# Graph layers over 103125 edges: adjacency propagation, then edge attention, normalised

A Trainium2 kernel in raw Bass, and a series of changes to it. Each change is traced through the code, then its result is given.

The tensor, scalar and vector engines first compute a slot and an eight-value record for each of 103125 edges, and Pool scatters the records into the DRAM table `slots` in 13 groups of two halves with 31 indirect DMAs each. The sync engine waits for `landed` and `edge_done`, then loads `slots` block by block into `r3`, from which the vector engine makes one-hot tiles and the tensor engine accumulates rows of the adjacency matrix in PSUM. Three propagation layers read that matrix back, and a second pass over `slots` computes the edge attention and the messages. All five engine programs run independently. Counting semaphores, raised by DMAs, engine instructions, `nop` or `sem_inc`, order every shared buffer.

## The inputs

The reference program's inputs, by name, type and shape:

~~~text
x: float32 [3125, 128]
src: int32 [103125]
dst: int32 [103125]
edge_attr_64: float32 [103125, 64]
edge_weight: float32 [103125]
L1_gnn_W_node: float32 [128, 128]
L1_gnn_W_edge: float32 [128, 64]
L1_gnn_a: float32 [4, 96]
~~~

## The kernel

This version passes the check below. Parts that the changes do not touch are left out, as marked.

~~~python
from contextlib import ExitStack
import numpy as np
import concourse.bass as bass
from concourse import mybir
F32, BF16, I32 = mybir.dt.float32, mybir.dt.bfloat16, mybir.dt.int32
ALU, ACT = mybir.AluOpType, mybir.ActivationFunctionType
AX = mybir.AxisListType
P = 128
N, D, E, DE = 3125, 128, 103125, 64
H, HD = 4, 32
NB = -(-N // P)
NL = N - (NB - 1) * P
NP = NB * P
NT = -(-E // P)
EL = E - (NT - 1) * P
TR = 7
RW = TR * P
RF, RL = divmod(E, RW)
RR = RF + 1
TP = RR * TR
BT = 2 * NB + 1
BTP = BT + 1
HT = BTP // 2
SLOTS = P * NB * BT
REC = 8
SG = 62
SH = SG // 2
NG = NT // SG
assert NG * SG == NT and RR <= P and BT == 51 and HT == 26
LAYERS = 3
EPS = 1e-5
BANK = 512
BPB = BANK // P
RING = 5
assert NB % RING == 0
def banks_of(n):
    return [list(range(s, min(s + BPB, n))) for s in range(0, n, BPB)]
def build(nc, x, src, dst, edge_attr, edge_weight, w_node, w_edge, att, out):
    ctx = ExitStack()
    slots = nc.dram_tensor("slots", (SLOTS + P, REC), F32, kind="Internal").ap()
    adj = nc.dram_tensor("adj", (NB, P, NP), F32, kind="Internal").ap()
    with ctx:
        def sb(name, shape, dt, c=ctx):
            return c.enter_context(nc.sbuf_tensor(name, shape, dt))
        def sem(name):
            return ctx.enter_context(nc.semaphore(name))
# ... lines 47 to 82 left out
        with ExitStack() as c:
# ... lines 84 to 87 left out
            wsp = sb("wsp", [P, 2, 3, HT], BF16, c)
            wres = sb("wres", [P, 2, 2, HT], F32, c)
            arow = sb("arow", [P, NP], F32, c)
        with ExitStack() as c:
# ... lines 92 to 94 left out
        with ExitStack() as c:
# ... lines 96 to 109 left out
            msp = sb("msp", [P, 3, H], BF16, c)
            emn = sb("emn", [P, H], F32, c)
            me = sb("me", [P, BTP, H], F32, c)
            ex = sb("ex", [P, BTP, H + 1], F32, c)
            msg = sb("msg", [P, 2, BPB, D], F32, c)
            hsp = sb("hsp", [P, NB, 3, D + 2 * H], BF16, c)
        st = sb("st", [P, 4, NB], F32)
        hx = ablk[:, 0:2, :].rearrange("p r n -> p (r n)")[:, 0:NB * (D + 2 * H)].rearrange("p (b n) -> p b n", b=NB)
        bank = [ctx.enter_context(nc.psum_tensor(f"bank{i}", [P, BANK], F32)) for i in range(8)]
        names = """consts clears ld_idx ld_w ld_x zeroed ea0 ea1 first_ready base_ready ahead_bc
            ahead_ready base_ps wt_ps wt_sb eaT_ps eaT_sb se_ps se_free rec_se place_ready place_ps place_sb
            place_free rec_ready staged armed half0 half1 landed need_ready edge_done
            r3a r3b r3_free0 r3_free1 oh_ready oh_used0 row_ps row_free row_sb diag_ps row_add adj_out
            a0 a1 a2 a3 a4 a_used0 a_used1 a_used2 a_used3 a_used4 stage_sb stage_free lay_ps lay_sb lay_T cur_sb
            x1_ready x1T_ps x1T_sb h_ps h_sb h_split
            r6_in r6_free s6_ready tr_ps tr_sb at_ps at_sb atT_ps z_sb zT_ps zs_sb v_ps m_sb emn_sb mg_ps arg_sb ex_sb
            hg_ps msg_sb msg_used num_free y_sb outs rs_var rs_std""".split()
        s = {n: sem(n) for n in names}
        e_rows = lambda t: t[0:RF * RW].rearrange("(r w) -> r w", w=RW)
        e_rest = lambda t: t[RF * RW:E].rearrange("(r w) -> r w", r=1)
        block = ctx.enter_context(nc.Block())
        @block.sync
        def _(sp):
            sp.wait_ge(s["clears"], 4)
            for a, t in ((src_i, src), (dst_i, dst)):
                sp.dma_start(a[0:RF, :], e_rows(t)).then_inc(s["ld_idx"], 16)
                sp.dma_start(a[RF:RF + 1, 0:RL], e_rest(t)).then_inc(s["ld_idx"], 16)
            for h in range(H):
                sp.dma_start(acat[h * HD:(h + 1) * HD, :, h], att[h, :].rearrange("(k d) -> d k", k=3),
                             allow_slow_non_contiguous=True).then_inc(s["ld_w"], 16)
            sp.dma_start(wn[:, :], w_node).then_inc(s["ld_w"], 16)
            for k in range(2):
                sp.dma_start(we2[:, k, :], w_edge).then_inc(s["ld_w"], 16)
            def load_attr(g, buf, tiles=SH, last=0):
                view = edge_attr[bass.ds(g * (SG * P), SG * P), :] if not last else None
                if view is not None:
                    view = view.rearrange("(k u p) d -> k p u d", k=2, p=P)
                    for k in range(2):
                        sp.dma_start(ea[:, buf, :, k, :], view[k]).then_inc(s[f"ea{buf}"], 16)
                else:
                    e0 = g * SG * P
                    sp.dma_start(ea[:, buf, :, 0, :], edge_attr[e0:e0 + SH * P, :].rearrange("(u p) d -> p u d", p=P))\
                        .then_inc(s[f"ea{buf}"], 16)
                    e0 += SH * P
                    sp.dma_start(ea[:, buf, 0:SH - 1, 1, :],
                                 edge_attr[e0:e0 + (SH - 1) * P, :].rearrange("(u p) d -> p u d", p=P))\
                        .then_inc(s[f"ea{buf}"], 16)
                    e0 += (SH - 1) * P
                    sp.dma_start(ea[0:EL, buf, SH - 1, 1, :], edge_attr[e0:E, :]).then_inc(s[f"ea{buf}"], 16)
            load_attr(0, 0)
            load_attr(1, 1)
            sp.wait_ge(s["consts"], 9)
            sp.dma_start(w_r[0:RF, :], e_rows(edge_weight)).then_inc(s["ld_x"], 16)
            sp.dma_start(w_r[RF:RF + 1, 0:RL], e_rest(edge_weight)).then_inc(s["ld_x"], 16)
            sp.dma_start(xs[:, 0:NB - 1, :], x[0:(NB - 1) * P, :].rearrange("(b p) d -> p b d", p=P))\
                .then_inc(s["ld_x"], 16)
            sp.dma_start(xs[0:NL, NB - 1, :], x[(NB - 1) * P:N, :]).then_inc(s["ld_x"], 16)
            sp.dma_start(slots[0:SLOTS, :].rearrange("(p j t) f -> p j (t f)", p=P, j=NB),
                         zrec[:, :].rearrange("p (o n) -> p o n", o=1).broadcast_to([P, NB, BT * REC]))\
                .then_inc(s["zeroed"], 16)
            sp.dma_start(slots[SLOTS:SLOTS + P, :], zrec[:, 0:REC]).then_inc(s["zeroed"], 16)
            with sp.Fori(1, NG // 2) as g2:
                for buf in range(2):
                    sp.wait_ge(s["eaT_ps"], (g2 * 2 + (buf - 1)) * -(-SH // BPB))
                    load_attr(g2 * 2 + buf, buf)
            sp.wait_ge(s["eaT_ps"], (NG - 2) * -(-SH // BPB))
            load_attr(NG - 1, 0, last=1)
            sp.wait_ge(s["landed"], 2 * NG + 2)
            sp.wait_ge(s["edge_done"], 2)
            all_slots = slots[0:SLOTS, :].rearrange("(p t) f -> p (t f)", p=P)
            with sp.Fori(0, NB) as j:
                for c in range(2):
                    sp.wait_ge(s[f"r3_free{c}"], j)
                    n = HT if c == 0 else HT - 1
                    sp.dma_start(r3[:, c, 0:n, :].rearrange("p t f -> p (t f)"),
                                 all_slots[:, bass.ds(j * (BT * REC) + c * HT * REC, n * REC)])\
                        .then_inc(s["r3a" if c == 0 else "r3b"], 16)
            sp.wait_ge(s["adj_out"], 16 * NB)
            with sp.Fori(0, LAYERS * NB // RING) as r:
                for u in range(RING):
# ... lines 190 to 193 left out
            with sp.Fori(0, NB) as j:
                sp.wait_ge(s["r6_free"], j)
                sp.dma_start(r6[:, 0:BT, :].rearrange("p t f -> p (t f)"),
                             all_slots[:, bass.ds(j * (BT * REC), BT * REC)]).then_inc(s["r6_in"], 16)
            sp.wait_ge(s["y_sb"], 1)
            sp.dma_start(out[0:(NB - 1) * P, :].rearrange("(b p) d -> p b d", p=P), cur[:, 0:NB - 1, :])\
                .then_inc(s["outs"], 16)
            sp.dma_start(out[(NB - 1) * P:N, :], cur[0:NL, NB - 1, :]).then_inc(s["outs"], 16)
            sp.wait_ge(s["outs"], 32)
        @block.gpsimd
        def _(pool):
            pool.memset(src_i[:, :], -1).then_inc(s["clears"], 1)
            pool.memset(dst_i[:, :], NP - 1).then_inc(s["clears"], 1)
            pool.memset(acat[:, :, :], 0.0).then_inc(s["clears"], 1)
            pool.memset(zrec[:, :], 0.0).then_inc(s["clears"], 1)
            c = s["consts"]
            pool.memset(w_r[:, :], 0.0).then_inc(c, 1)
            pool.memset(ident[:, :], 0.0).then_inc(c, 1)
            pool.memset(identb[:, :], 0.0).then_inc(c, 1)
            pool.memset(ones[:, :], 1.0).then_inc(c, 1)
            pool.memset(upper[:, :], 1.0).then_inc(c, 1)
            pool.memset(xs[:, NB - 1, :], 0.0).then_inc(c, 1)
            pool.memset(trash[:, 1:2], 1.0).then_inc(c, 1)
            pool.memset(zerob[:, :], 0.0).then_inc(c, 1)
            pool.memset(rec[:, :, 3:4], 0.0).then_inc(c, 1)
            pool.wait_ge(c, 9)
            pool.affine_select(out=ident[:, :], in_=ident[:, :], compare_op=ALU.not_equal, fill=1.0, base=0,
                               pattern=[[-1, P]], channel_multiplier=1).then_inc(c, 1)
            pool.affine_select(out=identb[:, :], in_=identb[:, :], compare_op=ALU.not_equal, fill=1.0, base=0,
                               pattern=[[-1, P]], channel_multiplier=1).then_inc(c, 1)
            pool.affine_select(out=upper[:, :], in_=upper[:, :], compare_op=ALU.is_ge, fill=0.0, base=-1,
                               pattern=[[1, P]], channel_multiplier=-1).then_inc(c, 1)
            pool.affine_select(out=trash[:, 1:2], in_=trash[:, 1:2], compare_op=ALU.is_ge, fill=0.0, base=EL - 1,
                               pattern=[[0, 1]], channel_multiplier=-1).then_inc(c, 1)
            pool.iota(trash[:, 0:1], pattern=[[0, 1]], base=SLOTS, channel_multiplier=1,
                      allow_small_or_imprecise_dtypes=True).then_inc(c, 1)
            pool.iota(iota_n[:, :], pattern=[[1, P]], base=1, channel_multiplier=0,
                      allow_small_or_imprecise_dtypes=True).then_inc(c, 1)
            pool.iota(iota_nt[:, :, :], pattern=[[1, P], [0, BTP]], base=1, channel_multiplier=0,
                      allow_small_or_imprecise_dtypes=True).then_inc(c, 1)
            pool.wait_ge(s["zeroed"], 32)
            pool.wait_ge(s["rec_ready"], 1)
            pool.wait_ge(s["rec_se"], NG)
            with pool.Fori(0, NG) as g:
                for k in range(2):
                    half = s[f"half{k}"]
                    pool.wait_ge(half, g * (16 * SH))
                    pool.sem_inc(s["landed"], 1)
                    pool.tensor_copy(st_rec[:, k, :, :], rec[:, bass.ds(g * SG + k * SH, SH), :]).then_inc(s["staged"], 1)
                    pool.tensor_copy(st_slot[:, k, :], slot_i[:, bass.ds(g * SG + k * SH, SH)]).then_inc(s["staged"], 1)
                    pool.wait_ge(s["staged"], g * 4 + (2 * k + 2))
                    pool.sem_inc(s["armed"], 1)
                    for u in range(SH):
                        pool.indirect_dma_start(
                            out=slots, out_offset=bass.IndirectOffsetOnAxis(ap=st_slot[:, k, u:u + 1], axis=0),
                            in_=st_rec[:, k, u, :], in_offset=None).then_inc(half, 16)
            for k in range(2):
                pool.wait_ge(s[f"half{k}"], NG * 16 * SH)
                pool.sem_inc(s["landed"], 1)
        @block.tensor
        def _(pe):
            pe.wait_ge(s["consts"], 16)
            pe.wait_ge(s["ld_w"], 16 * (H + 3))
            pe.transpose(bank[0][:, 0:D], wn[:, :], ident[:, :])
            pe.matmul(bank[1][:, 0:2 * H], wn[:, :], acat[:, 0:2, :].rearrange("p k h -> p (k h)"),
                      start=True, stop=True)
            pe.matmul(bank[2][:, 0:H], we2[:, :, :].rearrange("p k d -> p (k d)"), acat[:, 2, :],
                      start=True, stop=True).then_inc(s["wt_ps"], 1)
            pe.wait_ge(s["first_ready"], 1)
            pe.matmul(bank[3][:, 0:P], ones[:, :], diag[:, :], start=True, stop=True).then_inc(s["ahead_bc"], 1)
            pe.wait_ge(s["ahead_ready"], 1)
            pe.matmul(bank[4][:, 0:NB], ahead[:, :], lasts[:, :], start=True, stop=True).then_inc(s["base_ps"], 1)
            pe.wait_ge(s["wt_sb"], 1)
            chunks = [list(range(u, min(u + BPB, SH))) for u in range(0, SH, BPB)]
            NC = len(chunks)
            def group(g, buf, load_count):
                pe.wait_ge(s[f"ea{buf}"], load_count)
                for ci in range(NC + 1):
                    if ci < NC:
                        r = ci % 2
                        pe.wait_ge(s["eaT_sb"], g * NC + (ci - 1) if ci else g * NC - 0)
                        for k, u in enumerate(chunks[ci]):
                            m = pe.transpose(bank[5 + r][:, k * P:(k + 1) * P],
                                             ea[:, buf, u, :, :].rearrange("p k d -> p (k d)"), ident[:, :])
                        m.then_inc(s["eaT_ps"], 1)
                    if ci >= 1:
                        if ci == 1:
                            pe.wait_ge(s["rec_se"], g)
                        pe.wait_ge(s["eaT_sb"], g * NC + ci)
                        for k, u in enumerate(chunks[ci - 1]):
                            m = pe.matmul(bank[7][:, u * 2 * H:(u + 1) * 2 * H],
                                          eaT[:, (ci - 1) % 2, k * P:(k + 1) * P], wedge[:, :], start=True, stop=True)
                m.then_inc(s["se_ps"], 1)
            with pe.Fori(0, NG // 2) as g2:
                for buf in range(2):
                    group(g2 * 2 + buf, buf, (g2 + 1) * 32)
            group(NG - 1, 0, NG // 2 * 32 + 48)
            pe.wait_ge(s["place_ready"], 1)
            for n in range(4 * TR):
                f, b = n // TR, n % TR
                if n >= 2:
                    pe.wait_ge(s["place_sb"], n - 1)
                a = (rank, w_r, src1, dst1)[f]
                pe.transpose(bank[n % 2][:, 0:P], a[:, b * P:(b + 1) * P], ident[:, :]).then_inc(s["place_ps"], 1)
            groups = banks_of(NB)
            with pe.Fori(0, NB) as j:
                for i in range(NB):
                    if i % BPB == 0:
                        pe.wait_ge(s["row_free"], j * len(groups) + i // BPB)
                    n = 0
                    for t in (2 * i, 2 * i + 1):
                        c, u = divmod(t, HT)
                        if u == 0:
                            pe.wait_ge(s["oh_ready"], j * 2 + (c + 1))
                        for k in range(3):
                            m = pe.matmul(bank[i // BPB][:, i % BPB * P:(i % BPB + 1) * P], oh_d[:, c, :, u],
                                          oh_w[:, c, k, :, u], start=(n == 0), stop=(n == 5))
                            n += 1
                    if i == groups[i // BPB][-1]:
                        m.then_inc(s["row_ps"], 1)
                    elif 2 * i + 1 == HT - 1:
                        m.then_inc(s["oh_used0"], 1)
                pe.wait_ge(s["row_add"], j)
                for k in range(3):
                    m = pe.matmul(bank[7][:, 0:P], oh_d[:, 1, :, BT - 1 - HT], oh_w[:, 1, k, :, BT - 1 - HT],
                                  start=(k == 0), stop=(k == 2))
                m.then_inc(s["diag_ps"], 1)
            with pe.Fori(0, LAYERS) as l:
                pe.wait_ge(s["row_sb"], NB * len(groups))
                pe.wait_ge(s["cur_sb"], l * len(groups) + 1)
                for g, bs in enumerate(groups):
                    pe.matmul(bank[g][:, 0:len(bs) * P], zerob[:, 0:P], zerob[:, 0:len(bs) * P], start=True, stop=False)
                with pe.Fori(0, NB // RING) as r:
                    for u in range(RING):
                        pe.wait_ge(s[f"a{u}"], (l * (NB // RING) + r + 1) * 16)
                        pe.wait_ge(s["stage_sb"], l * NB + r * RING + (u + 1))
                        for g, bs in enumerate(groups):
# ... lines 331 to 347 left out
            W = D + 2 * H
# ... lines 349 to 359 left out
            NQ = BTP // BPB
            with pe.Fori(0, NB) as j:
                pe.wait_ge(s["num_free"], j)
                pe.wait_ge(s["s6_ready"], j + 1)
                for n in range(2 * NQ):
                    q, k = divmod(n, 2)
                    if n >= 4:
                        pe.wait_ge(s["tr_sb"], j * (2 * NQ) + (n - 3))
                    for v in range(BPB):
                        t = BPB * q + v
# ... lines 370 to 375 left out
                for t in range(BT):
                    if t % BPB == 0:
                        pe.wait_ge(s["tr_sb"], j * (2 * NQ) + (2 * (t // BPB) + 2))
                    o = bank[4 + t // 40][:, t % 40 * 3 * H:(t % 40 + 1) * 3 * H]
                    hs = hsp[:, t // 2, :, :] if t < BT - 1 else hsp[:, bass.ds(j, 1), :, :].rearrange("p o k n -> p (o k) n")
# ... lines 381 to 403 left out
                pe.wait_ge(s["ex_sb"], j + 1)
                for q in range(NQ + 1):
                    if q < NQ:
                        if q >= 2:
                            pe.wait_ge(s["msg_sb"], j * NQ + (q - 1))
                        for v in range(BPB):
                            t = BPB * q + v
                            if t < BT:
                                hs = hsp[:, t // 2, :, :] if t < BT - 1 else hsp[:, bass.ds(j, 1), :, :].rearrange("p o k n -> p (o k) n")
                                for k in range(3):
                                    m = pe.matmul(bank[3 + q % 2][:, v * P:(v + 1) * P], sT[:, t, :], hs[:, k, 0:D],
                                                  start=(k == 0), stop=(k == 2))
                        m.then_inc(s["hg_ps"], 1)
                    if q >= 1:
                        pe.wait_ge(s["msg_sb"], j * NQ + q)
                        for v in range(BPB):
                            t = BPB * (q - 1) + v
                            if t < BT:
                                pe.matmul(bank[5][:, 0:D], d6[:, t, :], msg[:, (q - 1) % 2, v, :],
                                          start=(t == 0), stop=(t == BT - 1))
                                m = pe.matmul(bank[6][:, 0:H + 1], d6[:, t, :], ex[:, t, :],
                                              start=(t == 0), stop=(t == BT - 1))
                        m.then_inc(s["msg_used"], 1)
        @block.scalar
        def _(act):
            act.wait_ge(s["wt_ps"], 1)
            act.copy(wext[:, 0:D], bank[0][:, 0:D])
            act.copy(wext[:, D:D + 2 * H], bank[1][:, 0:2 * H])
            act.mul(wedge[:, :], ones[:, 0:2 * H], 0.0)
            act.drain()
            act.copy(wedge[0:DE, 0:H], bank[2][0:DE, 0:H])
            act.copy(wedge[DE:2 * DE, H:2 * H], bank[2][DE:2 * DE, 0:H])
            act.drain()
            act.nop().then_inc(s["wt_sb"], 1)
            NC = -(-SH // BPB)
            def group(g):
                for ci in range(NC):
                    act.wait_ge(s["eaT_ps"], g * NC + (ci + 1))
                    w = (min(SH, BPB * (ci + 1)) - BPB * ci) * P
                    act.copy(eaT[:, ci % 2, 0:w], bank[5 + ci % 2][:, 0:w]).then_inc(s["eaT_sb"], 1)
                act.wait_ge(s["se_ps"], g + 1)
                act.copy(rec[:, bass.ds(g * SG, SG), H:2 * H].rearrange("p (k u) f -> p u k f", k=2),
                         bank[7][:, 0:SH * 2 * H].rearrange("p (u k f) -> p u k f", k=2, f=H)).then_inc(s["rec_se"], 1)
            with act.Fori(0, NG // 2) as g2:
                for b in range(2):
                    group(g2 * 2 + b)
            group(NG - 1)
            act.nop().then_inc(s["edge_done"], 1)
            groups = banks_of(NB)
            with act.Fori(0, NB) as j:
                act.wait_ge(s["adj_out"], j * 16)
                for g, bs in enumerate(groups):
                    act.wait_ge(s["row_ps"], j * len(groups) + (g + 1))
                    act.copy(arow[:, g * BANK:g * BANK + len(bs) * P], bank[g][:, 0:len(bs) * P])
                    act.drain()
                    act.nop().then_inc(s["row_free"], 1)
                    act.nop().then_inc(s["row_sb"], 1)
                act.wait_ge(s["row_add"], j + 1)
                act.dma_start(adj[bass.ds(j, 1), :, :].rearrange("o p n -> (o p) n"), arow[:, :])\
                    .then_inc(s["adj_out"], 16)
            with act.Fori(0, LAYERS) as l:
                act.wait_ge(s["cur_sb"], l * len(groups) + 1)
# ... lines 466 to 470 left out
                for g, bs in enumerate(groups):
                    act.wait_ge(s["lay_ps"], l * len(groups) + (g + 1))
                    act.copy(curT[:, g * BANK:g * BANK + len(bs) * P], bank[g][:, 0:len(bs) * P]).then_inc(s["lay_sb"], 1)
            act.wait_ge(s["rs_var"], 1)
            act.activation(st[:, 2, :], st[:, 1, :], ACT.Sqrt).then_inc(s["rs_std"], 1)
            for g, bs in enumerate(groups):
                act.wait_ge(s["x1T_ps"], g + 1)
                act.copy(curT[:, g * BANK:g * BANK + len(bs) * P], bank[g][:, 0:len(bs) * P]).then_inc(s["x1T_sb"], 1)
            W = D + 2 * H
# ... lines 480 to 484 left out
            NQ = BTP // BPB
            with act.Fori(0, NB) as j:
                act.wait_ge(s["num_free"], j)
                for n in range(2 * NQ):
                    q, k = divmod(n, 2)
                    act.wait_ge(s["tr_ps"], j * (2 * NQ) + (n + 1))
                    if k == 0:
                        act.copy(dT[:, BPB * q:BPB * (q + 1), :].rearrange("p t n -> p (t n)"), bank[n % 4][:, :])\
# ... lines 493 to 499 left out
                act.activation(ex[:, 0:BT, 0:H], me[:, 0:BT, :], ACT.Exp).then_inc(s["ex_sb"], 1)
            act.wait_ge(s["rs_var"], 2)
            act.activation(st[:, 2, :], st[:, 1, :], ACT.Sqrt).then_inc(s["rs_std"], 1)
        @block.vector
        def _(dve):
            def norm(dest, a, part):
# ... lines 506 to 518 left out
                dve.drain()
                dve.nop().then_inc(s["rs_var"], 1)
                dve.wait_ge(s["rs_std"], part)
                dve.reciprocal(st[:, 3, :], std)
                dve.drain()
                dve.tensor_tensor(dest, a, wide(st[:, 3, :]), ALU.mult)
                dve.drain()
            dve.wait_ge(s["ld_idx"], 64)
            dve.wait_ge(s["consts"], 16)
            dve.tensor_single_scalar(ti[:, 0, :], dst_i[:, :], 7, op=ALU.arith_shift_right)
            dve.tensor_single_scalar(ti[:, 1, :], src_i[:, :], 7, op=ALU.arith_shift_right)
# ... lines 530 to 534 left out
            dve.drain()
            dve.nop().then_inc(s["first_ready"], 1)
            dve.tensor_single_scalar(ti[:, 0, :], dst_i[:, :], P - 1, op=ALU.bitwise_and)
            dve.tensor_single_scalar(ti[:, 1, :], src_i[:, :], P - 1, op=ALU.bitwise_and)
# ... lines 539 to 547 left out
            for i in range(NB):
                dve.tensor_scalar(tmp[:, 2 + i % 2, :], tmp[:, 1, :], float(i + 1), 0.0, ALU.is_equal, ALU.add,
                                  accum_out=lasts[:, i:i + 1])
                dve.drain()
            dve.wait_ge(s["ahead_bc"], 1)
            dve.scalar_tensor_tensor(out=ahead[:, :], in0=bank[3][:, 0:P], scalar=dstb[:, RW - 1:RW], in1=upper[:, :],
                                     op0=ALU.is_equal, op1=ALU.mult)
            dve.drain()
            dve.nop().then_inc(s["ahead_ready"], 1)
            dve.wait_ge(s["base_ps"], 1)
            dve.tensor_copy(base[:, :], bank[4][:, 0:NB])
# ... lines 559 to 589 left out
            dve.scalar_tensor_tensor(out=rank[:, :], in0=rank[:, :], scalar=float(NB * BT), in1=tmp[:, 1, :],
                                     op0=ALU.mult, op1=ALU.add)
            dve.wait_ge(s["ld_x"], 64)
            dve.drain()
            dve.nop().then_inc(s["place_ready"], 1)
            for n in range(4 * TR):
                f, b = n // TR, n % TR
                o = (slot_i[:, :] if f == 0 else rec[:, :, f - 1]).rearrange("q (r b) -> q r b", b=TR)[:, :, b]
                dve.wait_ge(s["place_ps"], n + 1)
                dve.tensor_copy(o, bank[n % 2][:, 0:RR]).then_inc(s["place_sb"], 1)
            dve.drain()
            dve.tensor_copy(fix[:, 0:1], slot_i[:, NT - 1:NT])
            dve.drain()
            dve.tensor_tensor(fix[:, 1:2], fix[:, 0:1], trash[:, 0:1], ALU.subtract)
            dve.drain()
            dve.tensor_tensor(fix[:, 0:1], fix[:, 1:2], trash[:, 1:2], ALU.mult)
            dve.drain()
            dve.tensor_tensor(slot_i[:, NT - 1:NT], fix[:, 0:1], trash[:, 0:1], ALU.add)
            dve.drain()
            dve.nop().then_inc(s["rec_ready"], 1)
            dve.nop().then_inc(s["edge_done"], 1)
            dve.wait_ge(s["edge_done"], 2)
            dve.memset(r3[:, 1, HT - 1:HT, :], 0.0)
            iota_h = iota_nt[:, :, 0:HT]
            tall = lambda a: a.rearrange("p (o t) -> p o t", o=1).broadcast_to([P, P, HT])
            def one_hots(j, c):
                dve.wait_ge(s["r3a" if c == 0 else "r3b"], j * 16 + 16)
                r = r3[:, c, :, :]
                dve.tensor_copy(loc[:, c, 0, :], r[:, :, 1])
                dve.tensor_copy(loc[:, c, 1, :], r[:, :, 2])
                dve.tensor_copy(wsp[:, c, 0, :], r[:, :, 0])
                dve.drain()
                dve.tensor_tensor(wres[:, c, 0, :], r[:, :, 0], wsp[:, c, 0, :], ALU.subtract)
                dve.drain()
                dve.nop().then_inc(s[f"r3_free{c}"], 1)
                dve.tensor_copy(wsp[:, c, 1, :], wres[:, c, 0, :])
                dve.drain()
                dve.tensor_tensor(wres[:, c, 1, :], wres[:, c, 0, :], wsp[:, c, 1, :], ALU.subtract)
                dve.drain()
                dve.tensor_copy(wsp[:, c, 2, :], wres[:, c, 1, :])
                dve.wait_ge(s["oh_used0" if c == 0 else "diag_ps"], j)
                dve.tensor_tensor(oh_s[:, c, :, :], iota_h, tall(loc[:, c, 0, :]), ALU.is_equal)
                dve.tensor_tensor(oh_d[:, c, :, :], iota_h, tall(loc[:, c, 1, :]), ALU.is_equal)
                dve.drain()
                for k in range(3):
                    dve.tensor_tensor(oh_w[:, c, k, :, :], oh_s[:, c, :, :], tall(wsp[:, c, k, :]), ALU.mult)
                dve.drain()
                dve.nop().then_inc(s["oh_ready"], 1)
            def add_diagonal(j):
                dve.wait_ge(s["row_sb"], (j + 1) * len(banks_of(NB)))
                dve.wait_ge(s["diag_ps"], j + 1)
                a = arow[:, bass.ds(j * P, P)]
                dve.tensor_tensor(a, a, bank[7][:, 0:P], ALU.add)
                dve.drain()
                dve.nop().then_inc(s["row_add"], 1)
            one_hots(0, 0)
            one_hots(0, 1)
# ... lines 647 to 652 left out
            NGR = len(groups)
            dve.tensor_copy(cur[:, :, :], xs[:, :, :])
            dve.tensor_scalar(acc[:, :, :], xs[:, :, :], 2.0, None, ALU.mult)
            dve.drain()
            dve.nop().then_inc(s["cur_sb"], 1)
            for l in range(LAYERS):
                for g, bs in enumerate(groups):
# ... lines 660 to 664 left out
                    dve.drain()
                    dve.nop().then_inc(s["cur_sb"], 1)
            norm(cur[:, :, :], acc[:, :, :], 1)
            dve.nop().then_inc(s["x1_ready"], 1)
            dve.wait_ge(s["h_sb"], -(-NB // 3))
            for k in range(3):
# ... lines 671 to 680 left out
            dve.drain()
            dve.nop().then_inc(s["h_split"], 1)
            NQ = BTP // BPB
            RH = HT * H
            with dve.Fori(0, NB) as j:
# ... lines 686 to 693 left out
                dve.drain()
                dve.nop().then_inc(s["s6_ready"], 1)
                dve.wait_ge(s["at_ps"], j + 1)
                for lo, hi, b in ((0, 40, 4), (40, BT, 5)):
# ... lines 698 to 701 left out
                dve.drain()
                dve.nop().then_inc(s["r6_free"], 1)
                dve.scalar_tensor_tensor(out=sc[:, 0:BT, :], in0=sc2[:, 0:BT, :], scalar=0.2, in1=sc2[:, 0:BT, :],
                                         op0=ALU.mult, op1=ALU.max)
                dve.drain()
                dve.nop().then_inc(s["at_sb"], 1)
                dve.wait_ge(s["atT_ps"], j + 1)
                dve.tensor_copy(dlT[0:RH, :, :].rearrange("p k n -> p (k n)"), bank[6][0:RH, 2 * P:4 * P])
# ... lines 710 to 718 left out
                dve.drain()
                dve.nop().then_inc(s["z_sb"], 1)
                dve.wait_ge(s["zT_ps"], j + 1)
                dve.tensor_copy(zs[:, :, :].rearrange("p t h -> p (t h)"), bank[7][:, 0:BTP * H])
                dve.drain()
                dve.nop().then_inc(s["zs_sb"], 1)
                dve.wait_ge(s["v_ps"], j + 1)
                dve.tensor_reduce(mm[:, 0, :], bank[0][:, 0:BT * H].rearrange("p (t h) -> p h t", h=H), AX.X, ALU.max)
# ... lines 727 to 736 left out
                dve.drain()
                dve.nop().then_inc(s["m_sb"], 1)
                dve.wait_ge(s["mg_ps"], j + 1)
                for lo, hi, b in ((0, 40, 1), (40, BT, 2)):
# ... lines 741 to 744 left out
                dve.drain()
                dve.nop().then_inc(s["arg_sb"], 1)
                dve.wait_ge(s["ex_sb"], j + 1)
                for q in range(NQ):
                    n = min(BT, BPB * (q + 1)) - BPB * q
                    dve.wait_ge(s["hg_ps"], j * NQ + (q + 1))
                    if q >= 2:
                        dve.wait_ge(s["msg_used"], j * NQ + (q - 1))
                    dve.tensor_tensor(
                        msg[:, q % 2, 0:n, :].rearrange("p t (h d) -> p t h d", h=H),
                        bank[3 + q % 2][:, 0:n * P].rearrange("p (t h d) -> p t h d", h=H, d=HD),
                        ex[:, BPB * q:BPB * q + n, 0:H].rearrange("p t (h o) -> p t h o", o=1).broadcast_to([P, n, H, HD]),
                        ALU.mult).then_inc(s["msg_sb"], 1)
                dve.wait_ge(s["msg_used"], (j + 1) * NQ)
                dve.wait_ge(s["emn_sb"], j + 1)
                dve.tensor_scalar(mm[:, 1, :], bank[6][:, H:H + 1].broadcast_to([P, H]), -1.0, float(E), ALU.mult, ALU.add)
                dve.drain()
                dve.tensor_tensor(mm[:, 2, :], mm[:, 1, :], emn[:, :], ALU.mult)
                dve.drain()
                dve.tensor_tensor(mm[:, 1, :], mm[:, 2, :], bank[6][:, 0:H], ALU.add)
                dve.drain()
                dve.reciprocal(mm[:, 3, :], mm[:, 1, :])
                dve.drain()
# ... lines 768 to 770 left out
                dve.drain()
                dve.nop().then_inc(s["num_free"], 1)
            dve.tensor_tensor(acc[:, :, :], acc[:, :, :], cur[:, :, :], ALU.add)
            dve.drain()
            norm(cur[:, :, :], acc[:, :, :], 2)
            dve.nop().then_inc(s["y_sb"], 1)
INPUTS = ["x", "src", "dst", "edge_attr_64", "edge_weight", "L1_gnn_W_node", "L1_gnn_W_edge", "L1_gnn_a"]
def kernel(**inputs):
# ... lines 779 to 782 left out
    for name in INPUTS:
        a = np.ascontiguousarray(inputs[name])
        arrays[f"in_{name}"] = a
        args.append(nc.dram_tensor(f"in_{name}", a.shape, mybir.dt.from_np(a.dtype), kind="ExternalInput").ap())
    out = nc.dram_tensor("out", (N, D), F32, kind="ExternalOutput").ap()
# ... lines 788 to 791 left out
~~~

## The check

Each version is built for the chip and then run in the instruction-level simulator with its race detector on. The run must end, and the outputs must be finite and agree with the reference within bounds. A version can fail by a data race (a PSUM bank conflict among them), a semaphore race, a deadlock, NaN or inf, wrong values, a read of memory that it has not written, or a refusal by the build. The simulator fills memory that was never written with NaN and refuses most reads of bytes that still belong to an earlier tile.

## Change 1, to the kernel above

~~~diff
--- before.py
+++ after.py
@@ -118,7 +118,7 @@
         bank = [ctx.enter_context(nc.psum_tensor(f"bank{i}", [P, BANK], F32)) for i in range(8)]
         names = """consts clears ld_idx ld_w ld_x zeroed ea0 ea1 first_ready base_ready ahead_bc
             ahead_ready base_ps wt_ps wt_sb eaT_ps eaT_sb se_ps se_free rec_se place_ready place_ps place_sb
-            place_free rec_ready staged armed half0 half1 landed need_ready edge_done
+            place_free rec_ready staged half0 half1 landed need_ready edge_done
             r3a r3b r3_free0 r3_free1 oh_ready oh_used0 row_ps row_free row_sb diag_ps row_add adj_out
             a0 a1 a2 a3 a4 a_used0 a_used1 a_used2 a_used3 a_used4 stage_sb stage_free lay_ps lay_sb lay_T cur_sb
             x1_ready x1T_ps x1T_sb h_ps h_sb h_split
@@ -242,14 +242,13 @@
                     pool.tensor_copy(st_rec[:, k, :, :], rec[:, bass.ds(g * SG + k * SH, SH), :]).then_inc(s["staged"], 1)
                     pool.tensor_copy(st_slot[:, k, :], slot_i[:, bass.ds(g * SG + k * SH, SH)]).then_inc(s["staged"], 1)
                     pool.wait_ge(s["staged"], g * 4 + (2 * k + 2))
-                    pool.sem_inc(s["armed"], 1)
                     for u in range(SH):
                         pool.indirect_dma_start(
                             out=slots, out_offset=bass.IndirectOffsetOnAxis(ap=st_slot[:, k, u:u + 1], axis=0),
                             in_=st_rec[:, k, u, :], in_offset=None).then_inc(half, 16)
             for k in range(2):
                 pool.wait_ge(s[f"half{k}"], NG * 16 * SH)
-                pool.sem_inc(s["landed"], 1)
+                pool.nop().then_inc(s["landed"], 1)
         @block.tensor
         def _(pe):
             pe.wait_ge(s["consts"], 16)
~~~

The change removes the `armed` semaphore and its increment before the scatters, and issues the last two `landed` increments from `pool.nop().then_inc` instead of `pool.sem_inc`. Two things are to be checked: whether the wait on `staged` alone holds each `indirect_dma_start` until `st_rec` and `st_slot` are written, and whether `landed` reaches `2 * NG + 2` only after every scatter counted by `half0` and `half1` has landed.

Each trip `(g, k)` of the Pool loop issues two copies that add 1 each to `staged`, so after its pair the total is `g * 4 + (2 * k + 2)`. The wait before the scatters asks for exactly that number, and nothing else printed raises `staged`. The Trainium skill, in its GPSIMD Engine Reference, says that a Pool write is complete when its data is in SBUF and that a wait on its semaphore covers all Pool cores. So `st_rec` and `st_slot` are written before the first `indirect_dma_start`. No printed wait names `armed`.

`landed` gets 2 * 13 = 26 from the loop and 2 after it. Each half issues 13 * 31 = 403 scatters of 16, which is 6448, the value of `NG * 16 * SH`, so that count stands only when all of them have landed. Each closing `pool.nop()` follows its `wait_ge` in Pool's one instruction stream, and the wait itself vouches for the DMAs. Sync's 28 is the grand total, so `slots` is complete before `r3` is loaded from it.

Verdict: it passes the check.

Result: the version passed the check.

## Change 2, on top of change 1

~~~diff
--- before.py
+++ after.py
@@ -174,7 +174,7 @@
                     load_attr(g2 * 2 + buf, buf)
             sp.wait_ge(s["eaT_ps"], (NG - 2) * -(-SH // BPB))
             load_attr(NG - 1, 0, last=1)
-            sp.wait_ge(s["landed"], 2 * NG + 2)
+            sp.wait_ge(s["landed"], 2 * NG)
             sp.wait_ge(s["edge_done"], 2)
             all_slots = slots[0:SLOTS, :].rearrange("(p t) f -> p (t f)", p=P)
             with sp.Fori(0, NB) as j:
@@ -238,7 +238,7 @@
                 for k in range(2):
                     half = s[f"half{k}"]
                     pool.wait_ge(half, g * (16 * SH))
-                    pool.sem_inc(s["landed"], 1)
+                    pool.nop().then_inc(s["landed"], 1)
                     pool.tensor_copy(st_rec[:, k, :, :], rec[:, bass.ds(g * SG + k * SH, SH), :]).then_inc(s["staged"], 1)
                     pool.tensor_copy(st_slot[:, k, :], slot_i[:, bass.ds(g * SG + k * SH, SH)]).then_inc(s["staged"], 1)
                     pool.wait_ge(s["staged"], g * 4 + (2 * k + 2))
@@ -246,9 +246,9 @@
                         pool.indirect_dma_start(
                             out=slots, out_offset=bass.IndirectOffsetOnAxis(ap=st_slot[:, k, u:u + 1], axis=0),
                             in_=st_rec[:, k, u, :], in_offset=None).then_inc(half, 16)
-            for k in range(2):
-                pool.wait_ge(s[f"half{k}"], NG * 16 * SH)
-                pool.nop().then_inc(s["landed"], 1)
+            pool.wait_ge(s["half0"], NG * 16 * SH)
+            pool.wait_ge(s["half1"], NG * 16 * SH)
+            pool.nop().then_inc(s["landed"], 1)
         @block.tensor
         def _(pe):
             pe.wait_ge(s["consts"], 16)
~~~

The change issues the loop's `landed` increments from `pool.nop()`, replaces the two closing increments by one after the final waits on `half0` and `half1`, and has sync wait for `2 * NG`. Two things are to be checked: whether `landed` can reach `2 * NG` only after the last group's scatters into `slots` have landed, and whether each `st_rec` copy stays ordered after the wait on its half.

The group loop makes 13 * 2 = 26 trips, and every trip adds 1 to `landed` before its own copies and scatters. The closing `nop` makes the total 27, while sync now asks for `2 * NG` = 26. That value is reached by the trip `g = 12`, `k = 1`, without the closing increment. Up to there Pool has waited only for `half0` and `half1` at 12 * 496 = 5952 each. The 31 scatters of `g = 12`, `k = 0` are issued but unwaited, and the 31 of `k = 1` come after the increment. The final waits for 6448 stand behind the point at which sync is released.

The copies are not at fault: `pool.wait_ge(half, g * (16 * SH))` stands before the `nop` and both copies, and covers every earlier scatter of that half.

Sync's other wait, on `edge_done`, counts no scatter. It therefore loads `r3` from `all_slots` on its own DMA queue while Pool's last scatters may still be writing `slots`. No waited semaphore orders that read after those writes, which is a data race on `slots`.

Verdict: it fails with a data race.

Result: the version failed with a data race.

~~~text
RaceCondition: Single-core race (core 0)
READ(slots) without proper synchronization with prior op WRITE(slots) that updates half0 to 5968, but this READ only waited on half0 >= 5952. Both are SDMA packets (numbered per (queue, engine) ring, over the whole run, in the order their producers registered them): prior is packet #744 on SWDGE queue 0 (qPoolDynamic) engine 0; current is packets on HWDGE queue of SP (qSPDynamicHW) engines 0,1,2,3,4,5,6,7,8,9,10,11,12,13,14,15 (#88 on engine 0): different DMA queues, and nothing but a waited semaphore orders packets across queues. Remedy: wait the earlier DMA's semaphore before issuing the lat [cut]
[cut]
~~~

## Change 3, on top of change 1

This one passes the check and is taken as given; a later change starts from it.

~~~diff
--- before.py
+++ after.py
@@ -116,14 +116,14 @@
         st = sb("st", [P, 4, NB], F32)
         hx = ablk[:, 0:2, :].rearrange("p r n -> p (r n)")[:, 0:NB * (D + 2 * H)].rearrange("p (b n) -> p b n", b=NB)
         bank = [ctx.enter_context(nc.psum_tensor(f"bank{i}", [P, BANK], F32)) for i in range(8)]
-        names = """consts clears ld_idx ld_w ld_x zeroed ea0 ea1 first_ready base_ready ahead_bc
+        names = """consts clears ld_idx ld_w ld_x zeroed ea0 ea1 ea_free first_ready base_ready ahead_bc
             ahead_ready base_ps wt_ps wt_sb eaT_ps eaT_sb se_ps se_free rec_se place_ready place_ps place_sb
             place_free rec_ready staged half0 half1 landed need_ready edge_done
-            r3a r3b r3_free0 r3_free1 oh_ready oh_used0 row_ps row_free row_sb diag_ps row_add adj_out
+            r3a r3b r3_free0 r3_free1 oh_ready oh_used0 oh_used1 row_ps row_free row_sb diag_ps row_add adj_out
             a0 a1 a2 a3 a4 a_used0 a_used1 a_used2 a_used3 a_used4 stage_sb stage_free lay_ps lay_sb lay_T cur_sb
             x1_ready x1T_ps x1T_sb h_ps h_sb h_split
             r6_in r6_free s6_ready tr_ps tr_sb at_ps at_sb atT_ps z_sb zT_ps zs_sb v_ps m_sb emn_sb mg_ps arg_sb ex_sb
-            hg_ps msg_sb msg_used num_free y_sb outs rs_var rs_std""".split()
+            hg_ps msg_sb msg_used num_ps num_free y_sb outs rs_var rs_std""".split()
         s = {n: sem(n) for n in names}
         e_rows = lambda t: t[0:RF * RW].rearrange("(r w) -> r w", w=RW)
         e_rest = lambda t: t[RF * RW:E].rearrange("(r w) -> r w", r=1)
@@ -238,7 +238,7 @@
                 for k in range(2):
                     half = s[f"half{k}"]
                     pool.wait_ge(half, g * (16 * SH))
-                    pool.sem_inc(s["landed"], 1)
+                    pool.nop().then_inc(s["landed"], 1)
                     pool.tensor_copy(st_rec[:, k, :, :], rec[:, bass.ds(g * SG + k * SH, SH), :]).then_inc(s["staged"], 1)
                     pool.tensor_copy(st_slot[:, k, :], slot_i[:, bass.ds(g * SG + k * SH, SH)]).then_inc(s["staged"], 1)
                     pool.wait_ge(s["staged"], g * 4 + (2 * k + 2))
~~~

## Change 4, on top of change 3

~~~diff
--- before.py
+++ after.py
@@ -170,12 +170,12 @@
             sp.dma_start(slots[SLOTS:SLOTS + P, :], zrec[:, 0:REC]).then_inc(s["zeroed"], 16)
             with sp.Fori(1, NG // 2) as g2:
                 for buf in range(2):
-                    sp.wait_ge(s["eaT_ps"], (g2 * 2 + (buf - 1)) * -(-SH // BPB))
+                    sp.wait_ge(s["ea_free"], g2 * 2 + (buf - 1))
                     load_attr(g2 * 2 + buf, buf)
-            sp.wait_ge(s["eaT_ps"], (NG - 2) * -(-SH // BPB))
+            sp.wait_ge(s["ea_free"], NG - 2)
             load_attr(NG - 1, 0, last=1)
-            sp.wait_ge(s["landed"], 2 * NG + 2)
-            sp.wait_ge(s["edge_done"], 2)
+            sp.wait_ge(s["landed"], 2 * NG)
+            sp.wait_ge(s["edge_done"], 3)
             all_slots = slots[0:SLOTS, :].rearrange("(p t) f -> p (t f)", p=P)
             with sp.Fori(0, NB) as j:
                 for c in range(2):
@@ -246,9 +246,9 @@
                         pool.indirect_dma_start(
                             out=slots, out_offset=bass.IndirectOffsetOnAxis(ap=st_slot[:, k, u:u + 1], axis=0),
                             in_=st_rec[:, k, u, :], in_offset=None).then_inc(half, 16)
-            for k in range(2):
-                pool.wait_ge(s[f"half{k}"], NG * 16 * SH)
-                pool.nop().then_inc(s["landed"], 1)
+            pool.wait_ge(s["half0"], NG * 16 * SH)
+            pool.wait_ge(s["half1"], NG * 16 * SH)
+            pool.nop().then_inc(s["landed"], 1)
         @block.tensor
         def _(pe):
             pe.wait_ge(s["consts"], 16)
@@ -275,6 +275,8 @@
                             m = pe.transpose(bank[5 + r][:, k * P:(k + 1) * P],
                                              ea[:, buf, u, :, :].rearrange("p k d -> p (k d)"), ident[:, :])
                         m.then_inc(s["eaT_ps"], 1)
+                        if ci == NC - 1:
+                            pe.nop().then_inc(s["ea_free"], 1)
                     if ci >= 1:
                         if ci == 1:
                             pe.wait_ge(s["rec_se"], g)
@@ -294,6 +296,7 @@
                     pe.wait_ge(s["place_sb"], n - 1)
                 a = (rank, w_r, src1, dst1)[f]
                 pe.transpose(bank[n % 2][:, 0:P], a[:, b * P:(b + 1) * P], ident[:, :]).then_inc(s["place_ps"], 1)
+            pe.nop().then_inc(s["edge_done"], 1)
             groups = banks_of(NB)
             with pe.Fori(0, NB) as j:
                 for i in range(NB):
@@ -310,13 +313,14 @@
                             n += 1
                     if i == groups[i // BPB][-1]:
                         m.then_inc(s["row_ps"], 1)
-                    elif 2 * i + 1 == HT - 1:
-                        m.then_inc(s["oh_used0"], 1)
+                    if 2 * i + 1 == HT - 1:
+                        pe.nop().then_inc(s["oh_used0"], 1)
                 pe.wait_ge(s["row_add"], j)
                 for k in range(3):
                     m = pe.matmul(bank[7][:, 0:P], oh_d[:, 1, :, BT - 1 - HT], oh_w[:, 1, k, :, BT - 1 - HT],
                                   start=(k == 0), stop=(k == 2))
                 m.then_inc(s["diag_ps"], 1)
+                pe.nop().then_inc(s["oh_used1"], 1)
             with pe.Fori(0, LAYERS) as l:
                 pe.wait_ge(s["row_sb"], NB * len(groups))
                 pe.wait_ge(s["cur_sb"], l * len(groups) + 1)
@@ -423,6 +427,7 @@
                                 m = pe.matmul(bank[6][:, 0:H + 1], d6[:, t, :], ex[:, t, :],
                                               start=(t == 0), stop=(t == BT - 1))
                         m.then_inc(s["msg_used"], 1)
+                pe.nop().then_inc(s["num_ps"], 1)
         @block.scalar
         def _(act):
             act.wait_ge(s["wt_ps"], 1)
@@ -607,7 +612,7 @@
             dve.drain()
             dve.nop().then_inc(s["rec_ready"], 1)
             dve.nop().then_inc(s["edge_done"], 1)
-            dve.wait_ge(s["edge_done"], 2)
+            dve.wait_ge(s["edge_done"], 3)
             dve.memset(r3[:, 1, HT - 1:HT, :], 0.0)
             iota_h = iota_nt[:, :, 0:HT]
             tall = lambda a: a.rearrange("p (o t) -> p o t", o=1).broadcast_to([P, P, HT])
@@ -626,7 +631,7 @@
                 dve.tensor_tensor(wres[:, c, 1, :], wres[:, c, 0, :], wsp[:, c, 1, :], ALU.subtract)
                 dve.drain()
                 dve.tensor_copy(wsp[:, c, 2, :], wres[:, c, 1, :])
-                dve.wait_ge(s["oh_used0" if c == 0 else "diag_ps"], j)
+                dve.wait_ge(s[f"oh_used{c}"], j)
                 dve.tensor_tensor(oh_s[:, c, :, :], iota_h, tall(loc[:, c, 0, :]), ALU.is_equal)
                 dve.tensor_tensor(oh_d[:, c, :, :], iota_h, tall(loc[:, c, 1, :]), ALU.is_equal)
                 dve.drain()
@@ -754,7 +759,7 @@
                         bank[3 + q % 2][:, 0:n * P].rearrange("p (t h d) -> p t h d", h=H, d=HD),
                         ex[:, BPB * q:BPB * q + n, 0:H].rearrange("p t (h o) -> p t h o", o=1).broadcast_to([P, n, H, HD]),
                         ALU.mult).then_inc(s["msg_sb"], 1)
-                dve.wait_ge(s["msg_used"], (j + 1) * NQ)
+                dve.wait_ge(s["num_ps"], j + 1)
                 dve.wait_ge(s["emn_sb"], j + 1)
                 dve.tensor_scalar(mm[:, 1, :], bank[6][:, H:H + 1].broadcast_to([P, H]), -1.0, float(E), ALU.mult, ALU.add)
                 dve.drain()
~~~

The change moves several handshakes to new `pe.nop()` increments, raises the `edge_done` waits to 3, merges the closing `landed` increments into one and has sync wait for `2 * NG`. Two things are to be checked: whether `landed` reaches `2 * NG` only after the last scatters into `slots`, and whether `ea_free`, `oh_used0`, `oh_used1` and `num_ps` rise only once the tensor engine's preceding work has completed.

The loop alone adds 26 to `landed`, the last time at `g = 12`, `k = 1`, when the halves have been waited only to 12 * 496 = 5952. Sync's `2 * NG` is 26, so the merged closing increment is not needed and the last scatters into `slots` are uncovered. That is a fault, but sync reaches this wait only after its reloads of `ea`.

A group has `NC` = 8 chunks, and `ea_free` is raised by a `pe.nop()` after the last chunk's transposes. The Trainium skill, in its page on PSUM, says that a `nop` waits only for earlier instructions to be dispatched, so its increment is no completion signal. What is proven then is the wait on `eaT_sb` for six copies: chunks 0 to 5 are done. The transposes of tiles 24 to 30 may still be reading `ea[:, 0]`.

At `g2 = 1`, `buf = 0` sync waits for `ea_free` at 1, which group 0's `nop` supplies, and `load_attr(2, 0)` overwrites those tiles: a data race on `ea`. The `nop` increments of `oh_used0`, `oh_used1` and `num_ps` likewise report dispatch, not completion.

Verdict: it fails with a data race.

Result: the version failed with a data race.

~~~text
RaceCondition: Single-core race (core 0)
WRITE(ea) without proper synchronization with prior op READ(ea) which is PE instruction #50, but this WRITE is only synchronized with PE instructions through #45. The current op is SDMA packets on HWDGE queue of SP (qSPDynamicHW) engines 0,1,2,3,4,5,6,7,8,9,10,11,12,13,14,15 (#21 on engine 0).
Prior Instruction I-568 :  PE Matmult wait:S[eaT_sb]>=R[PE_tmp_560] out=[dt.float32@bank5_set:[[512, 128], [1, 128]]] in=[dt.float32@ident_set:[[128, 128], [1, 128]], dt.float32@ea_set+3072:[[7936, 128], [1, 128]]] start_tensor_calc=True stop_tensor_calc=True is_transpose=True tile_size=(128, 128) tile_position=(0, 0) 
[cut]
~~~

## Change 5, to the kernel above

~~~diff
--- before.py
+++ after.py
@@ -295,6 +295,7 @@
                     pe.wait_ge(s["place_sb"], n - 1)
                 a = (rank, w_r, src1, dst1)[f]
                 pe.transpose(bank[n % 2][:, 0:P], a[:, b * P:(b + 1) * P], ident[:, :]).then_inc(s["place_ps"], 1)
+            pe.nop().then_inc(s["edge_done"], 1)
             groups = banks_of(NB)
             with pe.Fori(0, NB) as j:
                 for i in range(NB):
@@ -311,8 +312,8 @@
                             n += 1
                     if i == groups[i // BPB][-1]:
                         m.then_inc(s["row_ps"], 1)
-                    elif 2 * i + 1 == HT - 1:
-                        m.then_inc(s["oh_used0"], 1)
+                    if 2 * i + 1 == HT - 1:
+                        pe.nop().then_inc(s["oh_used0"], 1)
                 pe.wait_ge(s["row_add"], j)
                 for k in range(3):
                     m = pe.matmul(bank[7][:, 0:P], oh_d[:, 1, :, BT - 1 - HT], oh_w[:, 1, k, :, BT - 1 - HT],
~~~

The change adds a tensor-engine increment of `edge_done` after the placement transposes, and moves the `oh_used0` increment from a matmul to a following `pe.nop()`. Two things are to be checked: whether `edge_done` at 2 still means that the scalar engine's last `group` and the vector engine's placement are both done, and whether `oh_used0` rises only after the matmuls reading the first half of `oh_d` and `oh_w` complete.

`edge_done` now has three sources of 1 each: the scalar engine after `group(NG - 1)`, the vector engine after placement, and the new `pe.nop()` after the 28 placement transposes. The waits in sync and in the vector program still ask for 2. At `dve.wait_ge(s["edge_done"], 2)` the vector engine's own 1 is in, so the second may come from the scalar engine or from the tensor engine.

The tensor engine can get there first. Its last `group` waits for `rec_se` at 12, and its placement waits for `place_ready` and `place_sb`. As printed, none of these needs the scalar engine's thirteenth copy into `rec`. Hence 2 no longer means that the scalar engine has finished, and the wait has two possible causes: a semaphore race at that line.

`oh_used0` is weakened as well. At `i = 12` the increment sat on the matmul and fired at its completion, while a `nop` fires once earlier instructions are dispatched. This comes later, since those matmuls need `oh_ready`, which the vector engine raises only after passing the wait on `edge_done`.

Verdict: it fails with a semaphore race.

Result: the version failed with a semaphore race.

~~~text
SemaphoreRace: DVE (I-2824) waits for semaphore $131 edge_done >= 2, which can be met by Activation (I-2127) (incremented it to 1) and also by PE (I-840) (incremented it to 2): on hardware the wait may pass after either.
~~~

## Change 6, to the kernel above

This one passes the check and is taken as given; a later change starts from it.

~~~diff
--- before.py
+++ after.py
@@ -242,7 +242,6 @@
                     pool.tensor_copy(st_rec[:, k, :, :], rec[:, bass.ds(g * SG + k * SH, SH), :]).then_inc(s["staged"], 1)
                     pool.tensor_copy(st_slot[:, k, :], slot_i[:, bass.ds(g * SG + k * SH, SH)]).then_inc(s["staged"], 1)
                     pool.wait_ge(s["staged"], g * 4 + (2 * k + 2))
-                    pool.sem_inc(s["armed"], 1)
                     for u in range(SH):
                         pool.indirect_dma_start(
                             out=slots, out_offset=bass.IndirectOffsetOnAxis(ap=st_slot[:, k, u:u + 1], axis=0),
~~~

## Change 7, on top of change 6

~~~diff
--- before.py
+++ after.py
@@ -238,7 +238,7 @@
                 for k in range(2):
                     half = s[f"half{k}"]
                     pool.wait_ge(half, g * (16 * SH))
-                    pool.sem_inc(s["landed"], 1)
+                    pool.nop().then_inc(s["landed"], 1)
                     pool.tensor_copy(st_rec[:, k, :, :], rec[:, bass.ds(g * SG + k * SH, SH), :]).then_inc(s["staged"], 1)
                     pool.tensor_copy(st_slot[:, k, :], slot_i[:, bass.ds(g * SG + k * SH, SH)]).then_inc(s["staged"], 1)
                     pool.wait_ge(s["staged"], g * 4 + (2 * k + 2))
@@ -248,7 +248,7 @@
                             in_=st_rec[:, k, u, :], in_offset=None).then_inc(half, 16)
             for k in range(2):
                 pool.wait_ge(s[f"half{k}"], NG * 16 * SH)
-                pool.sem_inc(s["landed"], 1)
+                pool.nop().then_inc(s["landed"], 1)
         @block.tensor
         def _(pe):
             pe.wait_ge(s["consts"], 16)
~~~

The change issues both `landed` increments, the one inside the group loop and the one after it, from `pool.nop().then_inc` instead of `pool.sem_inc`. Two things are to be checked: whether the `st_rec` and `st_slot` copies stay behind the wait on `half` with the `nop` between them, and whether `landed` reaches `2 * NG + 2` only after the final waits on `half0` and `half1` have passed.

In trip `g` Pool first waits until `half` is at `g * (16 * SH)`, that is 496 per earlier group. By then exactly `g * 31` scatters of that half have been issued, so the wait covers all of them, and each has finished reading `st_rec` and `st_slot`. The `nop` and then the copies follow in the same instruction stream and are reached only when the wait has passed. The `nop` touches no buffer, so the copies stay behind the wait just as they do with a `sem_inc` in that position.

The loop's 26 trips bring `landed` to 26. The remaining two increments each stand behind a wait for `NG * 16 * SH` = 6448, first on `half0`, then on `half1`. A half's 403 scatters sum to exactly 6448, so neither wait passes with a scatter outstanding. A `nop` does not wait for running engine work, but here the landing of the DMAs is proven by the wait in front of it. Sync asks for 28, the sum of all increments, and so reads `slots` after both waits.

Verdict: it passes the check.

Result: the version passed the check.

## Change 8, to the kernel above

~~~diff
--- before.py
+++ after.py
@@ -249,7 +249,7 @@
                             in_=st_rec[:, k, u, :], in_offset=None).then_inc(half, 16)
             for k in range(2):
                 pool.wait_ge(s[f"half{k}"], NG * 16 * SH)
-                pool.sem_inc(s["landed"], 1)
+                pool.nop().then_inc(s["landed"], 1)
         @block.tensor
         def _(pe):
             pe.wait_ge(s["consts"], 16)
~~~

The change issues the two `landed` increments after the group loop from `pool.nop().then_inc`, while the loop's increments of `landed` and `armed` stay `pool.sem_inc`. Two things are to be checked: whether `landed` reaches `2 * NG + 2` only after every scatter counted by `half0` and `half1` has landed in `slots`, and whether the two forms of `landed` increment take effect in program order.

Each of the 26 trips issues 31 scatters that add 16 to their half, so `half0` and `half1` each end at 13 * 31 * 16 = 6448. The closing code waits for `NG * 16 * SH`, the same 6448, on `half0`, adds 1 to `landed`, and does the same for `half1`. Each wait needs every engine's share of every scatter of its half, because the sum has no slack. The `nop` stands after the wait in Pool's stream and cannot be taken before it passes. It adds nothing about unfinished engine work, and nothing of that kind is needed, since the waited semaphore is raised by the DMAs themselves.

The loop's `pool.sem_inc` brings `landed` to 26 and the `nop` pair to 28. Both forms run on Pool's sequencer in the order of the code, and sync waits for 28, the full total, so it depends on all of them together. No partial mixture of the two forms reaches that number. The loads of `r3` therefore start when `slots` holds every record.

Verdict: it passes the check.

Result: the version passed the check.
